# A change to a kernel

A Trainium2 kernel in raw Bass. Each change is traced through the code before it is run; then its result is given, and at the end why.

## The inputs

From the reference program:

~~~python
kernel_name = 'mk_lm_tower_d1_tok_ids256_r4_a0cb89'
~~~

The reference program's inputs, by name, type and shape:

~~~text
x: int32 [8, 512]
L0_tok_emb: float32 [64, 128]
L0_tok_W_upd: float32 [128, 128]
L0_tok_b_upd: float32 [128]
L0_tok_W_f: float32 [128, 128]
L0_tok_b_f: float32 [128]
L0_tok_decay_param: float32 [1]
L0_tok_norm_g: float32 [128]
L0_tok_norm_b: float32 [128]
L0_tok_cms_ln_g: float32 [4, 128]
L0_tok_cms_ln_b: float32 [4, 128]
L0_tok_cms_W1: float32 [4, 128, 512]
L0_tok_cms_b1: float32 [4, 512]
L0_tok_cms_W2: float32 [4, 512, 128]
L0_tok_cms_b2: float32 [4, 128]
L0_tok_head_W: float32 [128, 64]
L0_tok_head_b: float32 [64]
L0_attn_t: float32 [4]
L0_attn_w_qkv: float32 [64, 384]
L0_attn_mem_kv: float32 [2, 4, 32, 4]
L0_attn_w_out: float32 [128, 64]
L0_attn_b_out: float32 [64]
L0_attn_g_out: float32 [64]
L0_attn_g_pre: float32 [64]
L0_ffn_gamma: float32 [64]
L0_ffn_beta: float32 [64]
L0_ffn_Wr: float32 [64, 8]
L0_ffn_br: float32 [8]
L0_ffn_W1: float32 [8, 64, 128]
L0_ffn_b1: float32 [8, 128]
L0_ffn_W2: float32 [8, 128, 64]
L0_ffn_b2: float32 [8, 64]
~~~

## The kernel

This version passes the check below. Parts that the changes do not touch are left out, as marked.

~~~python
import concourse.bass as bass
from concourse import mybir
from contextlib import ExitStack
fp32 = mybir.dt.float32
fp32r = mybir.dt.float32r
i32 = mybir.dt.int32
u32 = mybir.dt.uint32
ALU = mybir.AluOpType
ACT = mybir.ActivationFunctionType
AX = mybir.AxisListType
P = 128
B, S, V = 8, 512, 64
NT = S // P
D, L = 128, 4
F = 4 * D // P
D2 = 64
HEADS, DH, NMEM = 4, 32, 4
E = 8
# ... lines 19 to 21 left out
AHEAD = 5
SPREAD_BY_PE = 3
# ... lines 24 to 33 stand in the diff
C_LNG, C_LNB, C_B2 = 4, 8, 12
C_B1 = 16
C_GPRE, C_GAMMA, C_BETA = 32, 33, 34
C_EB1 = 35
C_MK = 43
NCOL = 47
R_HEADB, R_BOUT, R_GOUT, R_BR, R_DECAY = 0, 64, 128, 192, 200
NROW = 201
K_ID, K_CEN, K_BLK, K_II, K_BACK8, K_VOC, K_SEL, K_HALF = 0, 128, 256, 384, 448, 456, 457, 465
NCON = 466
LO_BY_DVE = (0, 4)
# ... lines 45 to 53 stand in the diff
    def __init__(self, engine, semaphore):
        self.engine, self.semaphore, self.n = engine, semaphore, 0
# ... lines 56 to 61 left out
def build(nc, tok_in, emb_in, wupd_in, wf_in, w1_in, w2_in, headw_in, cols_in, rows_in, cons_in,
          wqkv_in, wout_in, memv_in, wr_in, ew1_in, ew2_in, eb2_in, out_hbm):
    ctx = ExitStack()
    with ctx:
        def sb(name, shape, dt=fp32):
            return ctx.enter_context(nc.sbuf_tensor(name, shape, dt))
        def sem(name):
            return ctx.enter_context(nc.semaphore(name))
# ... lines 70 to 78 left out
        cols = sb("cols", [P, NCOL])
        rows = sb("rows", [P, NROW])
        cons = sb("cons", [P, NCON])
        headw = sb("headw", [P, D2])
        b1_fold = sb("b1_fold", [P, L * F])
# ... lines 84 to 95 left out
        ident = cons[:, K_ID:K_ID + P]
# ... lines 97 to 115 left out
        ew1_raw = sb("ew1_raw", [P, E * P])
        ew1 = sb("ew1", [P, 2, E * P], fp32r)
# ... lines 118 to 128 left out
        br_fold = sb("br_fold", [P, E])
        eb1_fold = sb("eb1_fold", [P, E])
        bout_share = sb("bout_share", [P, 2 * D2])
# ... lines 132 to 137 stand in the diff
        qT = sb("qT", [P, 2, S])
        sto = sb("sto", [P, 2, NT, 6])
# ... lines 140 to 146 left out
        KEXP = S + NMEM
# ... lines 148 to 156 left out
        v_sb, kT = rstd_row[:, 0:2, :], rstd_row[:, 2:4, :]
        kexp = two_rows(scratch_space, 0, KEXP)
# ... lines 159 to 168 left out
        zst1 = two_rows(ew1_raw[:, :], 0, S)
# ... lines 170 to 174 left out
        z_all = hid_hi[:, :, :, :].rearrange("p a f s -> p (a f s)")
        wT_all = hid_lo[:, :, :, :].rearrange("p a f s -> p (a f s)")
        NSLOT = 4
        hw_hi = weights_space[:, 3 * 2 * F * 2 * P:3 * 2 * F * 2 * P + NSLOT * S].bitcast(fp32r)
        hg = hid[:, 0, :, :]
# ... lines 180 to 183 left out
        ps = ctx.enter_context(nc.psum_tensor("ps", [P, 8, 512], fp32))
        bank = [ps[:, n, :] for n in range(8)]
        YB, TB, BB = 4, 6, 7
        ld = {n: sem("ld_" + n) for n in
# ... lines 188 to 201 left out
        late_scaled, late_hi_ready = sem("late_scaled"), sem("late_hi_ready")
# ... lines 203 to 205 left out
        decay_copied, scanned, pre_ready = sem("decay_copied"), sem("scanned"), sem("pre_ready")
        x_t, stats_ready, rstd_ready = sem("x_transposed"), sem("stats_ready"), sem("rstd_ready")
# ... lines 208 to 214 stand in the diff
        head_done, h0_ready, mv0_ready = sem("head_done"), sem("h0_ready"), sem("mv0_ready")
        sr_ready, xc_ready = sem("sr_ready"), sem("xc_ready")
        z_ready, zhi_ready, zlo_ready = sem("z_ready"), sem("zhi_ready"), sem("zlo_ready")
        res_ready = sem("residual_ready")
        z_t, zt_ready = sem("z_transposed"), sem("zt_ready")
        k_done, qv_done = sem("k_done"), sem("qv_done")
        kmax_ready, kexp_ready, v_ready = sem("kmax_ready"), sem("kexp_ready"), sem("v_ready")
        qsub_ready, qexp_ready, qn_ready = sem("qsub_ready"), sem("qexp_ready"), sem("qn_ready")
        k_t, kt_ready, q_t, qt_ready = sem("k_t"), sem("kt_ready"), sem("q_t"), sem("qt_ready")
        ctx_done, ctm_ready, m_done, m_ready = (sem("ctx_done"), sem("ctm_ready"), sem("m_done"),
                                                sem("m_ready"))
# ... lines 226 to 229 left out
        ez_t, ezt_ready, eza_ready = sem("ez_t"), sem("ezt_ready"), sem("eza_ready")
# ... lines 231 to 235 left out
        e1_done, wb_done, eg_done = sem("e1_done"), sem("wb_done"), sem("eg_done")
# ... lines 237 to 296 left out
        def _(pool):
# ... lines 298 to 351 left out
            def roots_of(b):
                pool.wait_ge(mv0_ready, b + 1)
                own.inc(pool.tensor_scalar(sr_in[:, b, 0, :], mv0[:, b, :, 1], EPS / 64e24, None, ALU.max))
                v = own.inc(pool.tensor_tensor(sr_in[:, b, 1, :], mv0[:, b, :, 1], eps_row[:, 0:NT], ALU.add))
                own.wait(v)
                half = mhalf[:, :].rearrange("p (k t) -> p k t", t=NT)
                pool.tensor_tensor(sr[:, b, :, :], sr_in[:, b, :, :], half, ALU.pow).then_inc(sr_ready, 1)
            def centred(b):
                if b >= 2:
                    pool.wait_ge(res_ready, b - 1)
                pool.tensor_tensor(tiles(xc[:, b % 2, :]), tiles(h0[:, b, :]), per_tile(mv0[:, b, :, 0], D2),
                                   ALU.subtract).then_inc(xc_ready, 1)
            def residual_base(b):
                pool.wait_ge(sr_ready, b + 1)
                pool.wait_ge(xc_ready, b + 1)
                pool.wait_ge(z_ready, b + 1)
                v = own.inc(pool.tensor_tensor(tiles(xc[:, b % 2, :]), tiles(xc[:, b % 2, :]),
                                               per_tile(sr[:, b, 1, :], D2), ALU.mult))
                own.wait(v)
                pool.tensor_tensor(h0[:, b, :], h0[:, b, :], xc[:, b % 2, :], ALU.add).then_inc(res_ready, 1)
            def output_norm(b, k):
# ... lines 373 to 375 left out
                v = own.inc(pool.tensor_tensor(e2o[:, k, 1, :], e2o[:, k, 0, :], mvo[:, k, :, 1], ALU.add))
# ... lines 377 to 380 left out
            def expert_norm(b, k):
                pool.wait_ge(mv1_ready, b + 1)
# ... lines 383 to 403 stand in the diff
                pool.tensor_tensor(hw_lo(slot), hw[:, slot, :], hw_hi[:, slot * S:(slot + 1) * S].bitcast(fp32),
# ... lines 405 to 416 stand in the diff
            act.wait_ge(ld["rows"], 16)
            act.activation(small[:, 0:1], rows[:, R_DECAY:R_DECAY + 1], ACT.Tanh, scale=0.5).then_inc(tanh_done, 1)
            def decays(n):
# ... lines 420 to 422 left out
                act.activation(scratch[:, 2 + n % 2, :], bank[n % 2], ACT.Copy).then_inc(decay_copied, 1)
            def affine(n):
                act.wait_ge(normed, n + 1 + FREE)
                act.activation(x[:, n, :], x[:, n, :], ACT.Identity, bias=cols[:, C_NB:C_NB + 1],
                               scale=cols[:, C_NG:C_NG + 1]).then_inc(x0_ready, 1)
            def w1_in(l):
                act.activation(scratch[:, 4 + l, :], w1_raw[:, l, :], ACT.Copy,
                               scale=cols[:, C_LNG + l:C_LNG + l + 1]).then_inc(w1_scaled, 1)
# ... lines 431 to 455 left out
            def xhi(j):
                act.wait_ge(normed, j + (B + 1) + FREE)
                act.activation(xn_hi[:, j % 2, :], xn[:, j % 2, :], ACT.Copy).then_inc(xhi_ready, 1)
            def gelu_of(j, f):
                act.wait_ge(mm1_done, j * F + (f + 1))
                act.activation(hid[:, j % 2, f, :], bank[f], ACT.Gelu,
                               bias=b1_fold[:, j // B * F + f:j // B * F + f + 1]).then_inc(gelu_done, 1)
            def hidden_hi_of(j, p):
                act.wait_ge(gelu_done, j * F + 2 * p + 2)
                act.activation(hid_hi[:, j % 2, 2 * p:2 * p + 2, :], hid[:, j % 2, 2 * p:2 * p + 2, :],
                               ACT.Copy).then_inc(hhi_ready, 1)
# ... lines 467 to 473 stand in the diff
                act.wait_ge(late_scaled, 2)
                act.activation(wqkv[:, 0, :], wqkv_g[:, :], ACT.Copy).then_inc(late_hi_ready, 1)
                act.activation(wr[:, 0, :], wr_g[:, :], ACT.Copy).then_inc(late_hi_ready, 1)
# ... lines 477 to 487 stand in the diff
            def expert_bias_hi():
                act.wait_ge(ld["eb2"], 16)
                act.activation(eb2_hi[:, :], eb2_raw[:, :], ACT.Copy).then_inc(late_hi_ready, 1)
            def z_hi(b, k):
                act.wait_ge(z_ready, b + 1)
                act.activation(tiles(zst[:, k, :], 2 * D2)[:, :, 0:D2].bitcast(fp32r), tiles(zf[:, k, :]),
                               ACT.Copy).then_inc(zhi_ready, 1)
# ... lines 495 to 517 left out
            def z_turned(b, k):
                act.wait_ge(z_t, b + 1)
                act.activation(zt[:, k, :], bank[4 * k], ACT.Copy).then_inc(zt_ready, 1)
            def exp_k(b, k):
                act.wait_ge(kmax_ready, b + 1)
                act.activation(kexp[:, k, 0:S], bank[4 * k + 1], ACT.Exp, bias=kstat[:, k, 1:2],
                               accum_out=kstat[:, k, 2:3])
                act.activation(kexp[:, k, S:S + NMEM], cols[:, C_MK:C_MK + NMEM], ACT.Exp,
                               bias=kstat[:, k, 1:2], accum_out=kstat[:, k, 3:4]).then_inc(kexp_ready, 1)
            def exp_q(b, k):
                act.wait_ge(qsub_ready, b + 1)
                act.activation(q_sb[:, b, :], q_sb[:, b, :], ACT.Exp).then_inc(qexp_ready, 1)
            def copy_v(b, k):
                act.wait_ge(qsub_ready, b + 1)
# ... lines 532 to 547 stand in the diff
                act.activation(tiles(zst1[:, k, :], 2 * D2)[:, :, 0:D2].bitcast(fp32r),
# ... lines 549 to 555 stand in the diff
                    act.wait_ge(router_done, b - 1)
                act.activation(lt_sb[0:2 * E, b % 2, :], bank[product_bank(b - 4)][0:2 * E, :],
                               ACT.Copy).then_inc(lt_copied, 1)
# ... lines 559 to 562 left out
            def copy_gates(b):
# ... lines 564 to 605 stand in the diff
                act.wait_ge(hw_ready, n + 1)
                act.activation(hw_hi[:, slot * S:(slot + 1) * S], hw[:, slot, :], ACT.Copy).then_inc(hwhi_act, 1)
            for n in range(UNITS + 4):
                m, u = divmod(n, E)
                if n < UNITS:
                    gelu(n)
                if 1 <= n <= UNITS:
# ... lines 613 to 634 stand in the diff
            for free in (stats_ready, normed, scanned, out_ready):
# ... lines 636 to 638 left out
            dve.wait_ge(ld["cols"], 16)
            dve.wait_ge(u_done, 1)
            v = own.inc(dve.tensor_scalar(uT, bank[7][:, 0:P], cols[:, C_BUPD:C_BUPD + 1], None, ALU.add))
# ... lines 642 to 645 left out
            dve.wait_ge(ld["cons"], 16)
# ... lines 647 to 699 left out
            for n in range(B + 4):
# ... lines 701 to 713 left out
                if n == B + 2:
# ... lines 715 to 724 stand in the diff
            def norm_x(j):
# ... lines 726 to 742 left out
            def residual(j):
                dve.wait_ge(mm2_done, j + 1)
                dve.scalar_tensor_tensor(x[:, j % B, :], bank[YB + j % 2], cols[:, C_B2 + j // B:C_B2 + j // B + 1],
                                         x[:, j % B, :], ALU.add, ALU.add).then_inc(x_ready, 1)
# ... lines 747 to 750 left out
            def output_weights():
                v = own.inc(dve.tensor_scalar(bout_share[:, 0:D2], rows[:, R_BOUT:R_BOUT + D2], 1.0 / HEADS, None, ALU.mult))
                dve.wait_ge(ld["wout"], 16)
                dve.tensor_tensor(wout[:, D2:P], wout[:, 0:D2], rows[:, R_GOUT:R_GOUT + D2], ALU.mult).then_inc(wout_gained, 1)
                own.wait(v)
                own.inc(dve.tensor_tensor(bout_share[:, D2:P], bout_share[:, 0:D2], rows[:, R_GOUT:R_GOUT + D2], ALU.mult))
            def projections_lo():
                dve.wait_ge(late_hi_ready, 2)
# ... lines 759 to 761 left out
                                  ALU.subtract).then_inc(wqkv_ready, 1)
# ... lines 763 to 769 stand in the diff
                dve.tensor_tensor(ew2[:, :, 1, :], ew2_raw[:, :, :], ew2[:, :, 0, :].bitcast(fp32),
                                  ALU.subtract).then_inc(late_weights, 1)
            def expert_bias_lo():
                dve.wait_ge(late_hi_ready, 6)
# ... lines 774 to 780 left out
            def expert_bias(v):
                own.wait(v)
                dve.tensor_tensor(eb2[0:4 * E, 0:D2], eb2_mix[:, :], eb2_hi[:, :].bitcast(fp32),
                                  ALU.add).then_inc(late_weights, 1)
# ... lines 785 to 794 left out
            def z_of(b, k):
                dve.wait_ge(sr_ready, b + 1)
                dve.wait_ge(xc_ready, b + 1)
                if b >= 2:
                    dve.wait_ge(zlo_ready, b - 1)
                dve.tensor_tensor(tiles(zf[:, k, :]), tiles(xc[:, k, :]), per_tile(sr[:, b, 0, :], D2),
                                  ALU.mult).then_inc(z_ready, 1)
            def z_lo(b, k):
                dve.wait_ge(zhi_ready, b + 1)
                st = tiles(zst[:, k, :], 2 * D2)
                dve.tensor_tensor(st[:, :, D2:2 * D2].bitcast(fp32r), tiles(zf[:, k, :]), st[:, :, 0:D2],
                                  ALU.subtract).then_inc(zlo_ready, 1)
            def head_out(b):
                dve.wait_ge(head_done, b + 1)
                dve.tensor_tensor(tiles(h0[:, b, :]), tiles(bank[HEAD_BANK[b % 2]][:, 0:NT * D2]), row64(R_HEADB),
                                  ALU.add).then_inc(h0_ready, 1)
# ... lines 811 to 814 left out
            for j in range(L * B):
# ... lines 816 to 849 left out
                if j == L * B - 2:
                    z_of(0, 0)
# ... lines 852 to 859 stand in the diff
            def negated(k, v):
# ... lines 861 to 865 left out
            def max_q(b, k):
                dve.wait_ge(qv_done, b + 1)
                own.inc(dve.reduce_max(qmax[:, k, :].rearrange("p (t h) -> p t h", h=HEADS), q_heads(k), AX.X))
            def sub_q(b, k, v):
                own.wait(v)
                dve.tensor_tensor(q_sb[:, b, :].rearrange("p (t h d) -> p t h d", t=NT, h=HEADS), q_heads(k),
                                  qmax[:, k, :].rearrange("p (t h) -> p t h", h=HEADS).unsqueeze(3)
                                  .broadcast_to([P, NT, HEADS, DH]), ALU.subtract).then_inc(qsub_ready, 1)
            def q_by_head(b):
                return q_sb[:, b, :].rearrange("p (a d) -> p a d", d=DH)
            def softmaxes(b, k):
# ... lines 877 to 891 left out
            def scaled_m(b, k, v):
                own.wait(v)
                dve.wait_ge(m_done, b + 1)
                dve.scalar_tensor_tensor(mx_sb[:, b % 4, :], bank[4 * k + 1][:, 2 * P:3 * P], kstat[:, k, 5:6],
                                         bout_share[:, :], ALU.mult, ALU.add).then_inc(m_ready, 1)
            def output_moments(b, k):
                dve.wait_ge(o_ready, b + 1)
                row_moments(tiles(o_sb[:, k, 0, :]), sto[:, k, :, :], mvo[:, k, :, :]).then_inc(mvo_ready, 1)
            def scaled_output(b, k):
# ... lines 901 to 907 left out
            def residual_moments(b, k):
                dve.wait_ge(h1_ready, b + 1)
                row_moments(tiles(h1[:, b, :]), st1[:, k, :, :], mv1[:, k, :, :]).then_inc(mv1_ready, 1)
            def expert_z(b, k):
# ... lines 912 to 919 left out
            def expert_z_lo(b, k):
                dve.wait_ge(ezhi_ready, b + 1)
                st = tiles(zst1[:, k, :], 2 * D2)
                dve.tensor_tensor(st[:, :, D2:2 * D2].bitcast(fp32r), tiles(ezf[:, k, :]), st[:, :, 0:D2],
                                  ALU.subtract).then_inc(ezlo_ready, 1)
# ... lines 925 to 932 left out
            def first_max(p):
# ... lines 934 to 943 left out
            def first_hot(p, v):
                r = rows_of(p)
                e1, o1 = (a[:, r, :] for a in (eq1, oh1))
                own.wait(v)
                chain(dve.tensor_tensor(e1, e1, later(), ALU.mult))
                chain(dve.reduce_max(top[:, 1, r], e1, AX.X))
                own.inc(dve.tensor_tensor(o1, e1, each(top[:, 1, r]), ALU.is_equal))
                return own.n
# ... lines 952 to 968 left out
            def weights(p, v):
# ... lines 970 to 976 left out
                own.inc(dve.tensor_tensor(w, w, total, ALU.add))
                return own.n
            def gates_out(p, v):
                r = rows_of(p)
                twice = wgt[:, r, :].unsqueeze(2).broadcast_to([P, GP, 2, E])
                parts = w_pad[:, r, 0:4 * E].rearrange("p r (c n) -> p r c n", c=2)
                own.wait(v)
# ... lines 984 to 1028 stand in the diff
            def dve_job(n):
                slot = n % NSLOT
                dve.wait_ge(eg_done, n + 1)
                dve.wait_ge(wb_done, n + 1)
                dve.tensor_tensor(hw[:, slot, :], hg[:, slot, :], bank[SPREAD_BANK[n % 2]],
                                  ALU.mult).then_inc(hw_ready, 1)
            def hidden_lo(n):
                slot = n % NSLOT
                dve.wait_ge(hwhi_act, n + 1)
                dve.tensor_tensor(hw_lo(slot), hw[:, slot, :], hw_hi[:, slot * S:(slot + 1) * S].bitcast(fp32),
                                  ALU.subtract).then_inc(hwlo_dve, 1)
            def output(b):
                dve.wait_ge(yt_done, b + 1)
                dve.tensor_tensor(h1[:, b, :], bank[6 + b % 2][:, 0:NT * D2], h1[:, b, :], ALU.add).then_inc(out_ready, 1)
            for n in range(UNITS + 6):
                m, u = divmod(n, E)
                if n < UNITS:
# ... lines 1046 to 1074 stand in the diff
        @block.tensor
        def _(pe):
            def mm(out, lhsT, rhs, start=True, stop=True):
                return pe.matmul(out, lhsT, rhs, start=start, stop=stop)
            pe.wait_ge(ld["cons"], 16)
            pe.wait_ge(ld["emb"], 16)
            pe.transpose(bank[6][:, 0:P], emb2, ident).then_inc(embt_done, 1)
            pe.wait_ge(ld["wupd"], 16)
            pe.wait_ge(embt_copied, 1)
            mm(bank[7][:, 0:P], wupd, embT).then_inc(u_done, 1)
            pe.wait_ge(ld["wf"], 16)
            pe.wait_ge(ld["cols"], 16)
            pe.wait_ge(u_ready, 2)
            mm(bank[4][:, 0:1], centre, cols[:, C_BF:C_BF + 1])
            mm(bank[5][:, 0:P], uT, wf).then_inc(tmem_done, 1)
# ... lines 1090 to 1120 left out
            def centre_w1(l):
# ... lines 1122 to 1128 left out
                mm(bank[W1_BANK[l]], centre, scratch[:, 4 + l, :]).then_inc(w1_centred, 1)
            def late_folds():
                for n in ("ew1", "wr"):
# ... lines 1132 to 1139 stand in the diff
            look_up_embedding(0)
            for n in range(B + 4):
# ... lines 1142 to 1150 left out
                if n >= W1_STEP - L and n < W1_STEP:
                    if n == W1_STEP - L:
                        pe.wait_ge(ld["w1"], 16)
                    bias_fold(n - (W1_STEP - L))
                if n < B:
# ... lines 1156 to 1163 stand in the diff
            pe.wait_ge(w1_lo_ready, L)
            def up(j):
                pe.wait_ge(xlo_ready, j + 1)
                for f in range(F):
                    if j:
                        pe.wait_ge(gelu_done, j * F + (f + 1 - F))
                    hi = w_all[:, j // B, 0, f, 0, :].bitcast(fp32r)
                    lo = w_all[:, j // B, 0, f, 1, :].bitcast(fp32r)
                    mm(bank[f], hi, xn_hi[:, j % 2, :], stop=False)
                    mm(bank[f], hi, xn_lo[:, j % 2, :], start=False, stop=False)
                    mm(bank[f], lo, xn_hi[:, j % 2, :], start=False).then_inc(mm1_done, 1)
# ... lines 1175 to 1187 left out
            def head(b):
                pe.wait_ge(x_ready, B * L + b + 1)
                if b >= 2:
                    pe.wait_ge(h0_ready, b - 1)
                for t in range(NT):
                    last = mm(bank[HEAD_BANK[b % 2]][:, t * D2:(t + 1) * D2], x[:, b, t * P:(t + 1) * P], headw[:, :])
                last.then_inc(head_done, 1)
# ... lines 1195 to 1209 left out
            def turn_z(src, dst):
                for t in range(NT):
                    last = pe.transpose(dst[:, t * P:(t + 1) * P], src[:, t * P:(t + 1) * P], ident)
                return last
            turned = dict(q=0, ez=0, gates=0)
            products = dict(o=0, lt=0, pairs=0)
            def wait_turned(n):
                if n["q"]:
                    pe.wait_ge(qt_ready, n["q"])
                if n["ez"]:
                    pe.wait_ge(eza_ready, n["ez"])
                if n["gates"]:
                    pe.wait_ge(gates_copied, n["gates"])
            def wait_products(n):
                if n["o"]:
                    pe.wait_ge(o_ready, n["o"])
                if n["lt"]:
                    pe.wait_ge(lt_copied, n["lt"])
                if n["pairs"]:
                    pe.wait_ge(logits_taken, n["pairs"])
# ... lines 1230 to 1242 stand in the diff
                for t in range(NT):
                    for h in range(2):
                        w = wqkv[:, h, :].rearrange("p (c n) -> p c n", c=3)[:, 0:3:2, :]
                        last = mm(qv[:, t, :, :], zt[:, k, t * P:(t + 1) * P], w, start=h == 0, stop=h == 1)
# ... lines 1247 to 1254 stand in the diff
                pe.wait_ge(v_ready, b + 1)
                cb = bank[4 * k + 1][:, P:2 * P]
                for t in range(NT):
                    mm(cb, v_sb[:, k, t * P:(t + 1) * P], kT[:, k, t * P:(t + 1) * P], start=t == 0, stop=False)
                mm(cb, memv[:, :], memT[0:NMEM, k, :], start=False).then_inc(ctx_done, 1)
# ... lines 1260 to 1266 stand in the diff
                turned["q"] += 1
            def projected_context(b, k):
                pe.wait_ge(ctm_ready, b + 1)
                mm(bank[4 * k + 1][:, 2 * P:3 * P], ctm[:, k, :], wout[:, :]).then_inc(m_done, 1)
            def attend(b, k):
# ... lines 1272 to 1278 stand in the diff
                last.then_inc(o_done, 1)
                products["o"] += 1
# ... lines 1281 to 1287 stand in the diff
                wait_products(products)
                mm(bank[product_bank(b - 4)][0:2 * E, :], wr[:, :, :].rearrange("p h e -> p (h e)"),
                   z_all[:, b * S:(b + 1) * S]).then_inc(lt_done, 1)
                products["lt"] += 1
            def logits(p):
                wait_products(products)
                to = bank[product_bank(2 * p - 2)]
# ... lines 1295 to 1302 left out
            def turn_gates(b):
                pe.wait_ge(gates_ready, b // 2 + 1)
                pe.wait_ge(pad_zeroed, 1)
                wait_turned(turned)
                to = bank[turning_bank(b - 1)]
                for t in range(NT):
                    last = pe.transpose(to[:, t * P:(t + 1) * P], w_pad[:, b * NT + t, :], ident)
                last.then_inc(gates_t, 1)
                turned["gates"] += 1
            pe.wait_ge(gelu_done, (L * B - 1) * F + 1)
            z_transposes(0, 0)
            down(L * B - 1)
            pe.wait_ge(x_ready, B * L + B - 1)
            for n in ("wout", "memv"):
                pe.wait_ge(ld[n], 16)
# ... lines 1318 to 1361 stand in the diff
                    pe.wait_ge(hw_ready, n - 1)
                mm(bank[SPREAD_BANK[n % 2]], sel[:, e:e + 1].broadcast_to([P, P]), row_of(wT_all, n)).then_inc(wb_done, 1)
            def bias_sum(n):
# ... lines 1365 to 1367 left out
                mm(bank[6 + b % 2], eb2[:, :], row_of(wT_all, n), stop=False)
            def second_products(n):
                b, e, slot = n // E, n % E, n % NSLOT
# ... lines 1371 to 1379 left out
            def turn_sum(b):
                pe.wait_ge(y_copied, b + 1)
                for t in range(NT):
                    last = mm(bank[6 + b % 2][:, t * D2:(t + 1) * D2], y_sb[:, b % 2, t * P:(t + 1) * P], stack2)
# ... lines 1384 to 1386 left out
            hidden(0)
            hidden(1)
            wait_turned(turned)
# ... lines 1390 to 1419 stand in the diff
    import numpy as np
    import concourse.bacc as bacc
# ... lines 1422 to 1428 left out
    cols = np.concatenate([
# ... lines 1430 to 1434 left out
    rows = np.concatenate([tok["head_b"], att["b_out"], att["g_out"], ffn["br"], tok["decay_param"]])
# ... lines 1436 to 1472 left out
~~~

## The check

Each version is built for the chip and then run in the instruction-level simulator with its race detector on. The run must end, and the outputs must be finite and agree with the reference within bounds. A version can fail by a data race, a semaphore race, a deadlock, NaN or inf, wrong values, a read of memory that it has not written, or a refusal by the build. The simulator fills memory that was never written with NaN and refuses most reads of bytes that still belong to an earlier tile.

## Change 1, to the kernel above

~~~diff
--- before.py
+++ after.py
@@ -24,10 +24,10 @@
 HALF = B // 2
 W1_STEP = 6
 HEAD_BANK = (7, 6)
-HIDDEN_BANK = (0, 4)
+HIDDEN_BANK = (0, 4, 5)
 SPREAD_BANK = (2, 3)
 EARLY_HEADS = 5
-FIRST_LAP = -B - 1
+FIRST_LAP = -B - 2
 W1_BANK = (5, 0, 1, 2)
 TOKC = B
 C_BUPD, C_BF, C_NG, C_NB = 0, 1, 2, 3
@@ -45,9 +45,9 @@
 LO_BY_POOL = tuple(e for e in range(E) if e not in LO_BY_DVE)
 UNITS = B * E
 def turning_bank(lap):
-    return 1 if lap >= 0 else 4 * (lap % 2) + 2
+    return 1 if lap >= 0 else 4 * ((lap + 1) % 2) + 2
 def product_bank(lap):
-    return 5 if lap >= 0 else 4 * (lap % 2) + 3
+    return 1 if lap >= 0 else 4 * ((lap + 1) % 2) + 3
 def units_before(n, of):
     return n // E * len(of) + sum(e < n % E for e in of)
 class Own:
@@ -132,6 +132,7 @@
         o_sb = sb("o_sb", [P, 2, 2, NT * D2])
         st0 = sb("st0", [P, B, NT, 6])
         mv0 = sb("mv0", [P, B, NT, 2])
+        ew1_g = sb("ew1_g", [P, E * P])
         sr_in = sb("sr_in", [P, B, 2, NT])
         sr = sb("sr", [P, B, 2, NT])
         ezf = sb("ezf", [P, 2, NT * D2])
@@ -208,7 +209,7 @@
         rstd_stored, rstd_loaded = sem("rstd_stored"), sem("rstd_loaded")
         rstd_bc, normed, x_ready = sem("rstd_broadcast"), sem("normed"), sem("x_ready")
         x0_ready, memory_looked_up = sem("x0_ready"), sem("memory_looked_up")
-        late_folds_done = sem("late_folds_done")
+        late_folds_done, folds_taken = sem("late_folds_done"), sem("folds_taken")
         xhi_ready, xlo_ready = sem("xhi_ready"), sem("xlo_ready")
         mm1_done, gelu_done = sem("mm1_done"), sem("gelu_done")
         hhi_ready, hlo_ready, mm2_done = sem("hhi_ready"), sem("hlo_ready"), sem("mm2_done")
@@ -383,21 +384,22 @@
                 v = own.inc(pool.tensor_scalar(t1s[:, k, :], mv1[:, k, :, 1], 1.0 + EPS, EPS * EPS, ALU.mult, ALU.add))
                 own.wait(v)
                 pool.tensor_tensor(s1[:, k, :], t1s[:, k, :], mhalf[:, 0:NT], ALU.pow).then_inc(s1_ready, 1)
-            for b in range(2):
+            for b in range(3):
                 roots_of(b)
                 centred(b)
-            residual_base(0)
+                if b:
+                    residual_base(b - 1)
             for m in range(FIRST_LAP, 0):
                 a = m - FIRST_LAP
-                if m + 5 >= 0:
-                    output_norm(m + 5, (m + 5) % 2)
+                if m + 7 >= 0:
+                    output_norm(m + 7, (m + 7) % 2)
+                if a + 3 < B:
+                    roots_of(a + 3)
+                    centred(a + 3)
                 if a + 2 < B:
-                    roots_of(a + 2)
-                    centred(a + 2)
-                if a + 1 < B:
-                    residual_base(a + 1)
-                if m + 5 >= 0:
-                    expert_norm(m + 5, (m + 5) % 2)
+                    residual_base(a + 2)
+                if m + 7 >= 0:
+                    expert_norm(m + 7, (m + 7) % 2)
             def hidden_lo(n):
                 slot = n % NSLOT
                 pool.wait_ge(hwhi_act, n + 1)
@@ -405,12 +407,12 @@
                                    ALU.subtract).then_inc(hwlo_pool, 1)
             for n in range(UNITS):
                 m, u = divmod(n, E)
-                if u == 0 and m + 5 < B:
-                    output_norm(m + 5, (m + 5) % 2)
+                if u == 0 and m + 7 < B:
+                    output_norm(m + 7, (m + 7) % 2)
                 if u in LO_BY_POOL:
                     hidden_lo(n)
-                if u == 6 and m + 5 < B:
-                    expert_norm(m + 5, (m + 5) % 2)
+                if u == 6 and m + 7 < B:
+                    expert_norm(m + 7, (m + 7) % 2)
         @block.scalar
         def _(act):
             act.preload_act_table(ACT.Gelu)
@@ -467,7 +469,6 @@
             def projection_scale():
                 for n in ("wqkv", "wr"):
                     act.wait_ge(ld[n], 16)
-                act.wait_ge(late_folds_done, 1)
                 for dst, src, gain in ((wqkv_g[:, :], wqkv_raw[:, :], C_GPRE), (wr_g[:, :], wr_raw[:, :], C_GAMMA)):
                     act.activation(dst, src, ACT.Copy, scale=cols[:, gain:gain + 1]).then_inc(late_scaled, 1)
             def projections_hi():
@@ -477,11 +478,13 @@
             def halves(ap, h):
                 return ap[:, h * (E * P // 2):(h + 1) * (E * P // 2)]
             def expert_scale(h):
-                act.activation(halves(ew1_raw, h), halves(ew1_raw, h), ACT.Copy,
+                if h == 0:
+                    act.wait_ge(ld["ew1"], 16)
+                act.activation(halves(ew1_g, h), halves(ew1_raw, h), ACT.Copy,
                                scale=cols[:, C_GAMMA:C_GAMMA + 1]).then_inc(late_scaled, 1)
             def first_layer_hi(h):
                 act.wait_ge(late_scaled, 3 + h)
-                act.activation(halves(ew1[:, 0, :], h), halves(ew1_raw, h), ACT.Copy).then_inc(late_hi_ready, 1)
+                act.activation(halves(ew1[:, 0, :], h), halves(ew1_g, h), ACT.Copy).then_inc(late_hi_ready, 1)
             def second_layer_hi():
                 act.wait_ge(ld["ew2"], 16)
                 act.activation(ew2[:, :, 0, :], ew2_raw[:, :, :], ACT.Copy).then_inc(late_hi_ready, 1)
@@ -532,16 +535,16 @@
                 act.activation(tiles(v_sb[:, k, :], P), qv_view(k)[:, :, 1, :], ACT.Copy).then_inc(v_ready, 1)
             def k_turned(b, k):
                 act.wait_ge(k_t, b + 1)
-                act.activation(kT[:, k, :], bank[4 * k], ACT.Copy)
+                act.activation(kT[:, k, :], bank[4 - 4 * k], ACT.Copy)
                 act.activation(memT[0:NMEM, k, :], bank[4 * k + 1][0:NMEM, 0:P], ACT.Copy).then_inc(kt_ready, 1)
             def q_turned(b, k):
                 act.wait_ge(q_t, b + 1)
-                act.activation(qT[:, k, :], bank[turning_bank(b - 6)], ACT.Copy).then_inc(qt_ready, 1)
+                act.activation(qT[:, k, :], bank[turning_bank(b - 8)], ACT.Copy).then_inc(qt_ready, 1)
             def attended(b, k):
                 act.wait_ge(o_done, b + 1)
                 if b >= 2:
                     act.wait_ge(h1_ready, b - 1)
-                act.activation(o_sb[:, k, :, :].rearrange("p w n -> p (w n)"), bank[product_bank(b - 6)],
+                act.activation(o_sb[:, k, :, :].rearrange("p w n -> p (w n)"), bank[product_bank(b - 8)],
                                ACT.Copy).then_inc(o_ready, 1)
             def ez_hi(b, k):
                 act.wait_ge(ez_ready, b + 1)
@@ -549,7 +552,7 @@
                                tiles(ezf[:, k, :]), ACT.Copy).then_inc(ezhi_ready, 1)
             def expert_z_turned(b):
                 act.wait_ge(ez_t, b + 1)
-                act.activation(z_all[:, b * S:(b + 1) * S], bank[turning_bank(b - 4)], ACT.Copy).then_inc(eza_ready, 1)
+                act.activation(z_all[:, b * S:(b + 1) * S], bank[turning_bank(b - 5)], ACT.Copy).then_inc(eza_ready, 1)
             def logits_out(b):
                 act.wait_ge(lt_done, b + 1)
                 if b >= 2:
@@ -564,42 +567,44 @@
                 act.wait_ge(gates_t, b + 1)
                 act.activation(wT_all[:, b * S:(b + 1) * S], bank[turning_bank(b - 1)], ACT.Copy,
                                scale=0.5).then_inc(gates_copied, 1)
+            z_hi(1, 1)
+            z_turned(0, 0)
+            act.preload_act_table(ACT.Exp)
             for m in range(FIRST_LAP, 0):
                 a, c = m - FIRST_LAP, m - FIRST_LAP - 1
-                if a < B:
-                    z_turned(a, a % 2)
-                if m == FIRST_LAP:
-                    act.preload_act_table(ACT.Exp)
-                if m == -1:
+                if m == -2:
                     act.preload_act_table(ACT.Gelu)
-                if c >= 0:
+                if 0 <= c < B:
                     k_turned(c, c % 2)
-                if m + 6 >= 0:
-                    q_turned(m + 6, m % 2)
-                if m + 4 >= 0:
-                    ez_hi(m + 4, m % 2)
+                if m + 8 >= 0:
+                    q_turned(m + 8, m % 2)
                 if m == -1:
                     gate(0)
                 if a < B:
                     exp_k(a, a % 2)
-                if a + 1 < B:
-                    z_hi(a + 1, (a + 1) % 2)
+                if a + 2 < B:
+                    z_hi(a + 2, a % 2)
                 if m + 6 >= 0:
-                    attended(m + 6, m % 2)
+                    ez_hi(m + 6, m % 2)
                 if a < B:
                     exp_q(a, a % 2)
                     copy_v(a, a % 2)
+                if a + 1 < B:
+                    z_turned(a + 1, (a + 1) % 2)
+                if m + 5 >= 0:
+                    expert_z_turned(m + 5)
                 if m + 4 >= 0:
-                    expert_z_turned(m + 4)
                     logits_out(m + 4)
                 if m == -1:
                     copy_gates(0)
+                if m + 8 >= 0:
+                    attended(m + 8, m % 2)
             def copy_sum(b):
                 act.wait_ge(y_done, b + 1)
                 act.activation(y_sb[:, b % 2, :], bank[6 + b % 2], ACT.Copy).then_inc(y_copied, 1)
             def gelu(n):
                 act.wait_ge(e1_done, n + 1)
-                act.activation(hg[:, n % NSLOT, :], bank[HIDDEN_BANK[n % 2]], ACT.Gelu,
+                act.activation(hg[:, n % NSLOT, :], bank[HIDDEN_BANK[n % 3]], ACT.Gelu,
                                bias=eb1_fold[:, n % E:n % E + 1]).then_inc(eg_done, 1)
             def hidden_hi(n):
                 slot = n % NSLOT
@@ -613,22 +618,16 @@
                     hidden_hi(n - 1)
                 if u == 0 and m % 2 and m < 6:
                     gate((m + 1) // 2)
-                if u == 1 and m + 6 < B:
-                    q_turned(m + 6, m % 2)
-                if u == 2 and m + 4 < B:
-                    ez_hi(m + 4, m % 2)
+                if u == 3 and m + 4 < B:
+                    logits_out(m + 4)
+                if u == 2 and m + 6 < B:
+                    ez_hi(m + 6, m % 2)
                 if u == SKEW and n >= E:
                     copy_sum(m - 1)
-                if u == 3 and m % 2 == 0 and m + 1 < B:
+                if u == 5 and m + 5 < B:
+                    expert_z_turned(m + 5)
+                if u == 7 and m + 1 < B:
                     copy_gates(m + 1)
-                if u == 4 and m + 6 < B:
-                    attended(m + 6, m % 2)
-                if u == 5 and m + 4 < B:
-                    expert_z_turned(m + 4)
-                if u == 7 and m % 2 and m + 1 < B:
-                    copy_gates(m + 1)
-                if u == 7 and m + 4 < B:
-                    logits_out(m + 4)
         @block.vector
         def _(dve):
             own = Own(dve, own_dve)
@@ -715,10 +714,7 @@
                     row_stats(2, B + 3)
                 if n == W1_STEP:
                     dve.wait_ge(folds_done, 1)
-                    dve.tensor_tensor(b1_fold[:, :], bank[5][:, 0:L * F], cols[:, C_B1:C_B1 + L * F], ALU.add)
-                    dve.wait_ge(late_folds_done, 1)
-                    dve.tensor_tensor(eb1_fold[:, :], bank[5][:, L * F:L * F + E], cols[:, C_EB1:C_EB1 + E], ALU.add)
-                    dve.tensor_tensor(br_fold[:, :], bank[5][:, L * F + E:L * F + 2 * E], rows[:, R_BR:R_BR + E],
+                    dve.tensor_tensor(b1_fold[:, :], bank[5][:, 0:L * F], cols[:, C_B1:C_B1 + L * F],
                                       ALU.add).then_inc(folds_ready, 1)
                 if n > W1_STEP and n - W1_STEP - 1 < L:
                     w1_lo(n - W1_STEP - 1)
@@ -763,7 +759,7 @@
             def first_layer_lo(h):
                 part = slice(h * (E * P // 2), (h + 1) * (E * P // 2))
                 dve.wait_ge(late_hi_ready, 3 + h)
-                dve.tensor_tensor(ew1[:, 1, part], ew1_raw[:, part], ew1[:, 0, part].bitcast(fp32),
+                dve.tensor_tensor(ew1[:, 1, part], ew1_g[:, part], ew1[:, 0, part].bitcast(fp32),
                                   ALU.subtract).then_inc(late_weights, 1)
             def second_layer_lo():
                 dve.wait_ge(late_hi_ready, 5)
@@ -852,8 +848,12 @@
             residual(L * B - 2)
             z_lo(0, 0)
             head_out(4)
+            z_of(1, 1)
+            residual(L * B - 1)
             head_moments(4)
-            residual(L * B - 1)
+            for b in range(5, B):
+                head_out(b)
+            z_lo(1, 1)
             def max_k(b, k):
                 dve.wait_ge(k_done, b + 1)
                 own.inc(dve.reduce_max(kstat[:, k, 0:1], bank[4 * k + 1], AX.X))
@@ -984,45 +984,49 @@
                 chain(dve.tensor_copy(parts[:, :, :, 0:E].bitcast(fp32r), twice))
                 dve.tensor_tensor(parts[:, :, :, E:2 * E].bitcast(fp32r), twice, parts[:, :, :, 0:E],
                                   ALU.subtract).then_inc(gates_ready, 1)
+            def expert_folds():
+                dve.wait_ge(late_folds_done, 1)
+                dve.tensor_tensor(eb1_fold[:, :], bank[1][:, 3 * P:3 * P + E], cols[:, C_EB1:C_EB1 + E], ALU.add)
+                dve.tensor_tensor(br_fold[:, :], bank[1][:, 3 * P + E:3 * P + 2 * E], rows[:, R_BR:R_BR + E],
+                                  ALU.add).then_inc(folds_taken, 1)
+            v_total = [0] * B
             for m in range(FIRST_LAP, 0):
                 a, c = m - FIRST_LAP, m - FIRST_LAP - 1
-                if c >= 0:
-                    v_total = softmaxes(c, c % 2)
-                if m + 5 >= 0:
-                    output_moments(m + 5, (m + 5) % 2)
-                if m == -2:
-                    v = first_max(0)
+                if m + 8 >= 0:
+                    scaled_m(m + 8, m % 2, v_total[m + 8])
+                if m == -8:
+                    expert_folds()
+                if 0 <= c < B:
+                    v_total[c] = softmaxes(c, c % 2)
                 if a < B:
                     max_k(a, a % 2)
                     negated(a % 2, own.n)
-                if m == FIRST_LAP:
-                    for b in range(5, B):
-                        head_out(b)
-                if a + 1 < B:
-                    z_of(a + 1, (a + 1) % 2)
-                if m + 4 >= 0:
-                    expert_z(m + 4, m % 2)
+                    max_q(a, a % 2)
+                    sub_q(a, a % 2, own.n)
                 if m == -2:
-                    v = first_hot(0, v)
+                    v = first_max(0)
                 if m == -1:
                     v = weights(0, v)
                     gates_out(0, v)
-                if c >= 0:
+                if m + 7 >= 0:
+                    output_moments(m + 7, (m + 7) % 2)
+                if a + 2 < B:
+                    z_of(a + 2, a % 2)
+                if m + 6 >= 0:
+                    expert_z(m + 6, m % 2)
+                if 0 <= c < B:
                     masked_context(c, c % 2)
-                if a < B:
-                    max_q(a, a % 2)
-                    sub_q(a, a % 2, own.n)
-                if a + 1 < B:
-                    z_lo(a + 1, (a + 1) % 2)
-                if m + 4 >= 0:
-                    expert_z_lo(m + 4, m % 2)
-                if c >= 0:
-                    scaled_m(c, c % 2, v_total)
+                if m == -2:
+                    v = first_hot(0, v)
+                if a + 2 < B:
+                    z_lo(a + 2, a % 2)
+                if m + 6 >= 0:
+                    expert_z_lo(m + 6, m % 2)
                 if a < 3:
                     head_moments(a + 5)
-                if m + 5 >= 0:
-                    scaled_output(m + 5, (m + 5) % 2)
-                    residual_moments(m + 5, (m + 5) % 2)
+                if m + 7 >= 0:
+                    scaled_output(m + 7, (m + 7) % 2)
+                    residual_moments(m + 7, (m + 7) % 2)
                 if m == -2:
                     v = second_max(0, v)
                     v = second_hot(0, v)
@@ -1046,29 +1050,29 @@
                     dve_job(n)
                 if 1 <= n <= UNITS and (n - 1) % E in LO_BY_DVE:
                     hidden_lo(n - 1)
-                if u == 0 and m + 5 < B:
-                    output_moments(m + 5, (m + 5) % 2)
-                if u == 1 and m + 4 < B:
-                    expert_z(m + 4, m % 2)
-                if u == 3 and m + 4 < B:
-                    expert_z_lo(m + 4, m % 2)
-                if u == 4 and m + 5 < B:
-                    scaled_output(m + 5, (m + 5) % 2)
-                if u == 5 and m + 5 < B:
-                    residual_moments(m + 5, (m + 5) % 2)
+                if u == 0 and m + 7 < B:
+                    output_moments(m + 7, (m + 7) % 2)
+                if u == 1 and m + 6 < B:
+                    expert_z(m + 6, m % 2)
+                if u == 3 and m + 6 < B:
+                    expert_z_lo(m + 6, m % 2)
+                if u == 4 and m + 7 < B:
+                    scaled_output(m + 7, (m + 7) % 2)
+                if u == 5 and m + 7 < B:
+                    residual_moments(m + 7, (m + 7) % 2)
                 if m % 2 == 0 and m < 6:
+                    if u == 1:
+                        v = first_max(m // 2 + 1)
                     if u == 2:
-                        v = first_max(m // 2 + 1)
-                    if u == 3:
                         v = first_hot(m // 2 + 1, v)
                     if u == 6:
                         v = second_max(m // 2 + 1, v)
                     if u == 7:
                         v = second_hot(m // 2 + 1, v)
                 if m % 2 and m < 6:
+                    if u == 1:
+                        v = weights((m + 1) // 2, v)
                     if u == 2:
-                        v = weights((m + 1) // 2, v)
-                    if u == 3:
                         gates_out((m + 1) // 2, v)
                 if u == SKEW + 2 and n >= E:
                     output(m - 1)
@@ -1132,8 +1136,8 @@
                     pe.wait_ge(ld[n], 16)
                 beta = cols[0:D2, C_BETA:C_BETA + 1]
                 for e in range(E):
-                    mm(bank[5][:, L * F + e:L * F + e + 1], ew1_raw[0:D2, e * P:(e + 1) * P], beta)
-                mm(bank[5][:, L * F + E:L * F + 2 * E], beta.broadcast_to([D2, P]),
+                    mm(bank[1][:, 3 * P + e:3 * P + e + 1], ew1_raw[0:D2, e * P:(e + 1) * P], beta)
+                mm(bank[1][:, 3 * P + E:3 * P + 2 * E], beta.broadcast_to([D2, P]),
                    wr_raw[0:D2, :]).then_inc(late_folds_done, 1)
             pe.wait_ge(tables_ready, 1)
             look_up(0)
@@ -1156,8 +1160,6 @@
                     turn(x[:, n, :], pre_ready, n + 1, n)
                 if n + 1 < B:
                     look_up_embedding(n + 1)
-                if n == W1_STEP - 1:
-                    late_folds()
                 if n >= W1_STEP and n - W1_STEP < L:
                     centre_w1(n - W1_STEP)
             broadcast(0, B)
@@ -1230,13 +1232,16 @@
             def z_transposes(b, k):
                 pe.wait_ge(zlo_ready, b + 1)
                 turn_z(zst[:, k, :], bank[4 * k]).then_inc(z_t, 1)
-            def qkv(b, k, turned, products):
+            def keys(b, k):
                 kb = bank[4 * k + 1]
                 pe.wait_ge(zt_ready, b + 1)
                 if b >= 2:
                     pe.wait_ge(m_ready, b - 1)
+                if b == 2:
+                    pe.wait_ge(folds_taken, 1)
                 mm(kb, wqkv[:, 0, P:2 * P], zt[:, k, :], stop=False)
                 mm(kb, wqkv[:, 1, P:2 * P], zt[:, k, :], start=False).then_inc(k_done, 1)
+            def queries_and_values(b, k, turned, products):
                 wait_turned(turned)
                 wait_products(products)
                 qv = qv_view(k)
@@ -1247,8 +1252,9 @@
                 last.then_inc(qv_done, 1)
             def k_transposes(b, k):
                 pe.wait_ge(kexp_ready, b + 1)
+                pe.wait_ge(zt_ready, min(b + 2, B))
                 for t in range(NT):
-                    pe.transpose(bank[4 * k][:, t * P:(t + 1) * P], kexp[:, k, t * P:(t + 1) * P], ident)
+                    pe.transpose(bank[4 - 4 * k][:, t * P:(t + 1) * P], kexp[:, k, t * P:(t + 1) * P], ident)
                 pe.transpose(bank[4 * k + 1][0:NMEM, 0:P], kexp[:, k, S:S + NMEM], ident).then_inc(k_t, 1)
             def context(b, k):
                 pe.wait_ge(kt_ready, b + 1)
@@ -1260,7 +1266,7 @@
             def q_transposes(b, k):
                 pe.wait_ge(qn_ready, b + 1)
                 wait_turned(turned)
-                to = bank[turning_bank(b - 6)]
+                to = bank[turning_bank(b - 8)]
                 for t in range(NT):
                     last = pe.transpose(to[:, t * P:(t + 1) * P], q_sb[:, b, t * P:(t + 1) * P], ident)
                 last.then_inc(q_t, 1)
@@ -1272,7 +1278,7 @@
                 pe.wait_ge(m_ready, b + 1)
                 pe.wait_ge(qt_ready, b + 1)
                 wait_products(products)
-                to = bank[product_bank(b - 6)].rearrange("p (w t c) -> p w t c", w=2, t=NT)
+                to = bank[product_bank(b - 8)].rearrange("p (w t c) -> p w t c", w=2, t=NT)
                 for t in range(NT):
                     last = mm(to[:, :, t, :], qT[:, k, t * P:(t + 1) * P],
                               mx_sb[:, b % 4, :].rearrange("p (w c) -> p w c", w=2))
@@ -1281,7 +1287,7 @@
             def expert_z_transposes(b, k):
                 pe.wait_ge(ezlo_ready, b + 1)
                 wait_turned(turned)
-                turn_z(zst1[:, k, :], bank[turning_bank(b - 4)]).then_inc(ez_t, 1)
+                turn_z(zst1[:, k, :], bank[turning_bank(b - 5)]).then_inc(ez_t, 1)
                 turned["ez"] += 1
             def route(b):
                 pe.wait_ge(eza_ready, b + 1)
@@ -1318,44 +1324,48 @@
             pe.wait_ge(wout_gained, 1)
             pe.wait_ge(wqkv_ready, 2)
             head(5)
+            head(6)
+            head(7)
+            pe.wait_ge(h0_ready, B)
             for m in range(FIRST_LAP, 0):
                 a, c = m - FIRST_LAP, m - FIRST_LAP - 1
                 turned_by_now, products_by_now = dict(turned), dict(products)
-                if 0 < a < B:
-                    z_transposes(a, a % 2)
-                if c >= 0:
+                if 0 <= c < B:
                     k_transposes(c, c % 2)
-                if m + 6 >= 0:
-                    pe.wait_ge(qsub_ready, c + 1)
-                    pe.wait_ge(v_ready, c + 1)
-                    q_transposes(m + 6, m % 2)
+                if m + 8 >= 0:
+                    pe.wait_ge(qsub_ready, min(c, B - 1) + 1)
+                    pe.wait_ge(v_ready, min(c, B - 1) + 1)
+                    q_transposes(m + 8, m % 2)
                 if m == -2:
                     logits(0)
                 if a < B:
-                    qkv(a, a % 2, turned_by_now, products_by_now)
-                if m == FIRST_LAP:
-                    head(6)
-                    head(7)
-                    pe.wait_ge(h0_ready, B)
-                if c >= 0:
+                    keys(a, a % 2)
+                    queries_and_values(a, a % 2, turned_by_now, products_by_now)
+                if m == -9:
+                    pe.wait_ge(kt_ready, 1)
+                    late_folds()
+                if 0 <= c < B:
                     context(c, c % 2)
-                if m + 6 >= 0:
-                    attend(m + 6, m % 2)
-                if c >= 0:
+                if a + 1 < B:
+                    z_transposes(a + 1, (a + 1) % 2)
+                if m + 5 >= 0:
+                    expert_z_transposes(m + 5, (m + 5) % 2)
+                if 0 <= c < B:
                     projected_context(c, c % 2)
                 if m + 4 >= 0:
-                    expert_z_transposes(m + 4, m % 2)
                     route(m + 4)
                 if m == -1:
                     turn_gates(0)
+                if m + 8 >= 0:
+                    attend(m + 8, m % 2)
             def row_of(buf, n):
                 return buf[:, n // E * S:(n // E + 1) * S]
             def hidden(n):
                 e = n % E
-                if n >= 2:
-                    pe.wait_ge(eg_done, n - 1)
-                mm(bank[HIDDEN_BANK[n % 2]], ew1[:, 0, e * P:(e + 1) * P], row_of(z_all, n), stop=False)
-                mm(bank[HIDDEN_BANK[n % 2]], ew1[:, 1, e * P:(e + 1) * P], row_of(z_all, n), start=False).then_inc(e1_done, 1)
+                if n >= 3:
+                    pe.wait_ge(eg_done, n - 2)
+                mm(bank[HIDDEN_BANK[n % 3]], ew1[:, 0, e * P:(e + 1) * P], row_of(z_all, n), stop=False)
+                mm(bank[HIDDEN_BANK[n % 3]], ew1[:, 1, e * P:(e + 1) * P], row_of(z_all, n), start=False).then_inc(e1_done, 1)
             def spread_gates(n):
                 e = n % E
                 if n >= 2:
@@ -1390,30 +1400,28 @@
             wait_products(products)
             for n in range(UNITS + 5):
                 m, u = divmod(n, E)
-                if 2 <= n < UNITS:
-                    hidden(n)
                 if n < UNITS:
                     if u == 0:
                         pe.wait_ge(gates_copied, m + 1)
                     spread_gates(n)
                     if u == 0:
                         bias_sum(n)
+                if 2 <= n + 1 < UNITS:
+                    hidden(n + 1)
                 if SKEW <= n < UNITS + SKEW:
                     second_products(n - SKEW)
-                if u == 0 and m + 6 < B:
-                    q_transposes(m + 6, m % 2)
-                if u == 1 and m % 2 == 0 and m < 6:
+                if u == 0 and m % 2 == 0 and m < 6:
+                    wait_turned(turned)
                     logits(m // 2 + 1)
-                if u == 2 and m % 2 == 0 and m + 1 < B:
+                if u == 2 and m + 4 < B:
+                    wait_turned(turned)
+                    route(m + 4)
+                if u == 4 and m + 5 < B:
+                    wait_products(products)
+                    expert_z_transposes(m + 5, (m + 5) % 2)
+                if u == 6 and m + 1 < B:
+                    wait_products(products)
                     turn_gates(m + 1)
-                if u == 3 and m + 6 < B:
-                    attend(m + 6, m % 2)
-                if u == 4 and m + 4 < B:
-                    expert_z_transposes(m + 4, m % 2)
-                if u == 6 and m % 2 and m + 1 < B:
-                    turn_gates(m + 1)
-                if u == 6 and m + 4 < B:
-                    route(m + 4)
                 if u == SKEW + 1 and n >= E:
                     turn_sum(m - 1)
 def kernel(**inputs):
~~~

### Trace

**1. Hunks in order.**
- Constants: HIDDEN_BANK gains bank 5. FIRST_LAP becomes -10. turning_bank and product_bank flip lap parity, and laps >= 0 both use bank 1.
- New SBUF `ew1_g` (4 KiB) and semaphore `folds_taken`.
- Pool: three `roots_of`/`centred` up front; norms move from m+5 to m+7, centring to a+3, residual_base to a+2.
- Scalar: `late_folds_done` wait dropped; `expert_scale` writes `ew1_g`; k_turned reads bank 4-4k; lap order and offsets change; gelu rotates three banks.
- Vector: expert folds leave bank 5 for bank 1 at m=-8; z_of/z_lo(1,1) and head_out(5..7) move ahead of the laps; scaled_m runs one lap later.
- Tensor: late_folds moves to m=-9; qkv is split; k_transposes uses the other z bank; hidden runs one unit ahead; the steady-loop schedule changes.

**2. Bank parity.** Even lap: `4*((lap+1)%2)+2` = 6 and product 7. Odd lap: 2 and 3. Since a=m+10, a and m share parity. Assuming qv_view(k) (its body is left out) is banks 4k+2 and 4k+3, an even lap puts qv in 2,3 and turns in 6,7. The indices agree: q uses b-8 with b=m+8, ez b-5 with m+5, route b-4 with m+4, gates b-1 with m+1. logits(0) runs at m=-2 in bank 7, that lap's product bank.

**3. Is the qv pair free when turned into?** At a=2 q_transposes(0) follows `qsub_ready` >= 2 and `v_ready` >= 2, so qv(1) in 6,7 has been read. At a=8 and a=9 the wait is min(c,7)+1 = 8. In the other direction, queries_and_values waits on the lap-start snapshot, which covers the previous lap's turns in its pair.

**4. Banks 0 and 4.** In lap a, k_transposes(c) writes bank 4*(a%2), which held z(a). `pe.wait_ge(zt_ready, min(b + 2, B))` with b=a-1 is exactly a+1, and z_turned(a) ran in the Scalar queue one lap earlier. k_turned reads `bank[4 - 4 * k]`, the same bank. z_transposes(a+1) then writes the bank that k_transposes(c-1) filled; context(c-1) already waited for its `kt_ready`. Last trip, c=7: bank 0, last read by k_turned(5). Closed.

**5. Banks 1 and 5 between laps.** keys(b) waits `m_ready` >= b-1, so scaled_m(b-2) has read its bank. That instruction is now first in Vector's lap a (m+8 = a-2), after projected_context(a-2) in PE's lap a-1. `v_total[m+8]` was stored when c=a-2, one lap before. kstat column 5 for that parity is rewritten only by a later softmax. The wait therefore forms no cycle.

**6. The folds in bank 1.** At m=-9 PE waits `kt_ready` >= 1: max_k(0), exp_k(0) and the memT copy have all read bank 1. The folds write columns 384 to 399; context(0) then uses 128:256 and projected_context(0) 256:384. As the Trainium skill's PSUM page says, `first_mm` clears bits over the bank and leaves data, and no group is open across the folds. Could Vector's fold read collide with a PE write to bank 1? It follows scaled_m(0), which waited `m_done` >= 1, the last PE write of lap 1 there. The next write is keys(2), held by `if b == 2: pe.wait_ge(folds_taken, 1)`. In between, k_transposes(1) touches banks 0 and 5. Scalar reads bank 1 only after keys(2). Closed.

**7. Fold consumers.** gelu(n) reads eb1_fold; PE waited `folds_taken`, which reaches Scalar through `e1_done`. The eb1_fold instruction precedes the incrementing one on Vector's FIFO queue. br_fold is read on Vector at m=-2, after waits on PE semaphores raised after `folds_taken`. b1_fold now carries the single `folds_ready` increment, so its count is unchanged.

**8. Raw weights.** Scalar no longer overwrites ew1_raw; it scales into `ew1_g` after `ld["ew1"]`, and both later readers name `ew1_g`. Next writer of ew1_raw is ez_hi(0) through zst1 at m=-6, far behind the folds through PE-ordered semaphores. wr_raw's allocation is left out; whether anything overlays it by then is not visible.

**9. Start-up order.** Pool: centred(2) waits `res_ready` >= 1, now given by residual_base(0) in trip b=1. residual_base(1) waits `z_ready` >= 2, from z_of(1,1) ahead of the laps. Vector: z_of(1,1) needs only centred(1). residual(31) waits on down(31), which waits on z_transposes(0), fed by z_lo(0,0) already issued. head(7) needs x_ready 40 and `h0_ready` >= 6; head_out(5) supplies it. z_lo(1,1) waits z_hi(1,1), which precedes z_turned(0) on Scalar. No cycle. The storage of zf and zst is left out, so an overlay there stays unseen.

**10. A middle lap, m=-5 (a=5, c=4).**
- PE: k_transposes(4), q_transposes(3), keys(5), qv(5), context(4), z_transposes(6), ez transposes(0), projected_context(4), attend(3).
- Scalar: k_turned(4), q_turned(3), exp_k(5), z_hi(7), ez_hi(1), exp_q, copy_v, z_turned(6), expert_z_turned(0), attended(3).
- Vector: scaled_m(3), softmaxes(4), max_k, max_q, sub_q, output_moments(2), z_of(7), expert_z(1), masked_context(4), and so on.

Each cross wait points to an earlier lap or an earlier place in this one. zst1[k] for ez_hi(1) is fresh; ez_hi(2) in the next lap follows expert_z_turned(0). z_hi(7) overwrites zst[1] after z_turned(5). z_of(7) needs centred(7), done by Pool in lap a=4.

**11. Last laps.** At m=-2 logits(0) in bank 7 is released by first_max(0); route(2) and attend(6) wait on that through wait_products. Scalar's logits_out precedes attended, matching PE. The Gelu preload falls at a=8, after the last Exp at a=7. At m=-1 gate(0), weights, gates_out, turn_gates(0), copy_gates(0) chain forward.

**12. Steady loop, bank 1.** Uses per lap: logits u=0, route u=2, ez u=4, gates u=6. Each has both wait_turned and wait_products, one inside and one added. ez(5..7) falls at m=0..2, routes 4..7 at m=0..3, logits(1..3) at m=0,2,4. logits(2) needs lt 4 and 5: done. gates_out(1) at m=1, u=2 precedes turn_gates(2) at u=6.

**13. Three hidden banks.** hidden(n) waits eg_done n-2, which is gelu(n-3), the bank's former reader. Prologue units 0 and 1, then `hidden(n + 1)` from n=1 to 62, cover 2..63 once. hg slots: before gelu(n), hidden_hi(n-2) waited hw_ready n-1, beyond the needed n-3. Bank 5's last scaled_m(7) is covered by attend(7). spread_gates(0) in bank 2 waits gates_copied 1.

**14. Weighing.** No fault was found in the printed lines. What remains is unseen overlays and the 4 KiB growth, whose total cannot be formed. The riskiest new access is the fold read of bank 1, closed by `pe.wait_ge(folds_taken, 1)`. The forecast is a pass.

Verdict before the run: it passes the check (chance of passing: 82 in 100).

### Result

The version passed the check.

## Why change 1 passed

A near version failed with a data race:

~~~text
PsumBankConflict: PSUM bank conflict (core 0): DVE READ(ps) and the earlier PE WRITE(ps) both use PSUM bank 1, partitions 0-31, and nothing orders them: the earlier instruction is PE instruction #1099 and engine DVE is only synchronized with PE instructions through #1090.
Prior Instruction I-5196 :  PE Matmult out=[dt.float32@ps_set+904:[[4096, 128], [1, 8]]] in=[dt.float32@wr_raw_set:[[8, 64], [1, 8]], dt.float32@cols_set+34:[[47, 64], [0, 128]]] start_tensor_calc=True stop_tensor_calc=True tile_size=(64, 128) tile_position=(0, 0)  update:S[late_folds_done]++1
[cut]
~~~

From that version to this one:

~~~diff
--- before.py
+++ after.py
@@ -619,5 +619,5 @@
                 if u == 0 and m % 2 and m < 6:
                     gate((m + 1) // 2)
-                if u == 1 and m + 4 < B:
+                if u == 3 and m + 4 < B:
                     logits_out(m + 4)
                 if u == 2 and m + 6 < B:
@@ -1062,7 +1062,7 @@
                     residual_moments(m + 7, (m + 7) % 2)
                 if m % 2 == 0 and m < 6:
-                    if u == 3:
+                    if u == 1:
                         v = first_max(m // 2 + 1)
-                    if u == 4:
+                    if u == 2:
                         v = first_hot(m // 2 + 1, v)
                     if u == 6:
@@ -1337,11 +1337,14 @@
                     pe.wait_ge(v_ready, min(c, B - 1) + 1)
                     q_transposes(m + 8, m % 2)
+                if m == -2:
+                    logits(0)
                 if a < B:
                     keys(a, a % 2)
                     queries_and_values(a, a % 2, turned_by_now, products_by_now)
+                if m == -9:
+                    pe.wait_ge(kt_ready, 1)
+                    late_folds()
                 if 0 <= c < B:
                     context(c, c % 2)
-                if m == -9:
-                    late_folds()
                 if a + 1 < B:
                     z_transposes(a + 1, (a + 1) % 2)
@@ -1352,6 +1355,4 @@
                 if m + 4 >= 0:
                     route(m + 4)
-                if m == -2:
-                    logits(0)
                 if m == -1:
                     turn_gates(0)
@@ -1410,9 +1411,10 @@
                 if SKEW <= n < UNITS + SKEW:
                     second_products(n - SKEW)
-                if u == 0 and m + 4 < B:
+                if u == 0 and m % 2 == 0 and m < 6:
+                    wait_turned(turned)
+                    logits(m // 2 + 1)
+                if u == 2 and m + 4 < B:
                     wait_turned(turned)
                     route(m + 4)
-                if u == 2 and m % 2 == 0 and m < 6:
-                    logits(m // 2 + 1)
                 if u == 4 and m + 5 < B:
                     wait_products(products)
~~~

The place to look at is lap m=-9, where the expert folds and context(0) share bank 1. In the near version `late_folds()` came after `context(c, c % 2)`. The context's last matmul raises `ctx_done`. The folds are eight one-column matmuls plus one, nine in all, and the message fits: DVE is synchronized through PE #1090, and the fold's last matmul, which updates `late_folds_done`, is #1099. A DVE read released by `ctx_done` could thus meet those nine writes in bank 1. The reader is likely `masked_context(0)`, whose body is left out.

In this version the folds precede `context`. MATMULs complete in program order (the Trainium skill's TensorE page), so `ctx_done` now covers them. Moving them up exposes them to Scalar's memT read of bank 1, which `pe.wait_ge(kt_ready, 1)` closes; a version with the move but without that wait was not run. On the far side, `pe.wait_ge(folds_taken, 1)` holds keys(2) until the fold columns are read.

The rule comes from the message and the skill's PSUM page: two engines must be ordered on one bank and quadrant, disjoint columns included. The other lines differing between the versions are not tied to this message.

On a chip. No chip run of this version is shown, and a pass in the simulator leaves that open.

The trace in hindsight. The forecast was right. Step 6 decided most of it: it traced the folds into bank 1, found the `kt_ready` wait and the `folds_taken` wait, and set context(0) after the folds. It did not test the fold writes against Vector's masked-context read, the pair that likely failed in the near version, so the order of the folds before context(0) was noted but not used as the closing reason. Step 14 accordingly ranked the fold read, not the fold write, as riskiest.

Steps 2, 8 and 9 said they rested on left-out lines; steps 5, 7 and 11 also did, over kstat column 5, the place where br_fold is read and the release by `first_max(0)`. The pass settles the overlay and space doubts for the simulator and build.

To carry over. When a write is moved into a PSUM bank that another engine reads after a semaphore, check on which side of the incrementing matmul the write stands: a write issued after it is not covered by that semaphore, even in other columns of the bank.
